# A change to a kernel

A Trainium2 kernel in raw Bass. Each change is traced through the code before it is run; then its result is given, and at the end why.

## The inputs

From the reference program:

~~~python
kernel_name = 'mk_conv_preact_d2_conv_nhwc192_r2_d35baf'
~~~

The reference program's inputs, by name, type and shape:

~~~text
x: float32 [2, 128, 128, 96]
L0_conv_w_qkv: float32 [1, 1, 96, 288]
L0_conv_b_qkv: float32 [288]
L0_conv_w_dw: float32 [3, 3, 1, 288]
L0_conv_b_dw: float32 [288]
L0_conv_temperature: float32 [1, 4, 1, 1]
L0_conv_w_out: float32 [1, 1, 96, 96]
L0_conv_b_out: float32 [96]
~~~

## The kernel

This version passes the check below. Parts that the changes do not touch are left out, as marked.

~~~python
from contextlib import ExitStack
import concourse.bass as bass
from concourse import mybir
ALU = mybir.AluOpType
ACT = mybir.ActivationFunctionType
X = mybir.AxisListType.X
F32 = mybir.dt.float32
F16 = mybir.dt.float16
BF16 = mybir.dt.bfloat16
I32 = mybir.dt.int32
U32 = mybir.dt.uint32
P = 128
B, H, W, C = 2, 128, 128, 96
# ... lines 14 to 16 left out
GN = 32
GC = C // GN
TAPS = [(dy, dx) for dy in range(3) for dx in range(3)]
WSCALE = 1024.0
PLANE = W * C
MG = 16
MC = 8
KK = 9
MR = MC * KK
HM, WM = W - 2, C - 2
# ... lines 27 to 31 left out
QROWS = 32
NQ = H // QROWS
CK = 3 * MC
CW = 5 * CK
# ... lines 36 to 39 left out
class Count:
    def __init__(self, eng, sem):
        self.eng, self.sem, self.n = eng, sem, 0
    def done(self, ins):
        self.n += 1
        ins.then_inc(self.sem, 1)
        return self.n
    def then_wait(self, ins):
        self.eng.wait_ge(self.sem, self.done(ins))
def chunk_stats(nc, img, row, stats, q, groups):
    for g in groups:
        last = nc.vector.bn_stats(stats[:, g, bass.ds(q, 1), :].rearrange("p a s -> p (a s)"),
                                  img[:, bass.ds(row, QROWS), GC * g:GC * g + GC])
    return last
def group_stats_local(nc, c, stats, part, dev):
    parts = stats[:].rearrange("p g q (e s) -> p g (q e) s", s=3)
    m, v = parts[:, :, :, 1], parts[:, :, :, 2]
    c.then_wait(nc.vector.tensor_reduce(part[:, 0, :], m, X, ALU.add))
    nc.vector.tensor_reduce(part[:, 1, :], v, X, ALU.add)
    c.then_wait(nc.vector.tensor_scalar(part[:, 0, :], part[:, 0, :], 0.5 / NQ, None, ALU.mult))
    c.then_wait(nc.vector.tensor_tensor(dev[:], m, part[:, 0, :].unsqueeze(2).to_broadcast([P, GN, 2 * NQ]),
                                        ALU.subtract))
    c.then_wait(nc.vector.tensor_tensor(dev[:], dev[:], dev[:], ALU.mult))
    c.then_wait(nc.vector.tensor_reduce(part[:, 2, :], dev[:], X, ALU.add))
    c.then_wait(nc.vector.scalar_tensor_tensor(part[:, 1, :], part[:, 2, :], float(QROWS * GC // 2),
                                               part[:, 1, :], ALU.mult, ALU.add))
    c.then_wait(nc.vector.tensor_scalar(part[:, 1, :], part[:, 1, :], 1.0 / (H * GC), None, ALU.mult))
def group_stats(nc, dve, c, stats, dev, part, ps, mom, ready, summed, rooted):
    group_stats_local(nc, c, stats, part, dev)
    c.then_wait(nc.vector.tensor_copy(part[:, 3, :], part[:, 0, :]))
# ... lines 70 to 72 left out
    c.then_wait(nc.vector.tensor_tensor(part[:, 0, :], part[:, 0, :], mom[:, 0, :], ALU.subtract))
    c.then_wait(nc.vector.tensor_tensor(part[:, 0, :], part[:, 0, :], part[:, 0, :], ALU.mult))
    c.then_wait(nc.vector.tensor_tensor(part[:, 1, :], part[:, 1, :], part[:, 0, :], ALU.add))
# ... lines 76 to 83 left out
def group_stats_root(nc, act, k, ps, mom, summed, rooted):
    act.wait_ge(summed, 2)
    nc.scalar.activation(mom[:, 1, :], ps[:, 1, :], ACT.Sqrt, bias=k["eps"][:, 0:1]).then_inc(rooted, 1)
STACKS, STACKS_C = 4, 9
def stack_weights(eng, hi, lo, wa, wb, wc, sem, sem_c):
    def move(dst, src, sem):
        eng.dma_start(dst, src).then_inc(sem, 16)
    by_dx = lambda t, lines, dx: t[lines].rearrange("p (a b) o -> p a b o", b=3)[:, :, dx, :]
    move(wa[0:C], hi[0:C], sem)
    move(wa[C:P], hi[0:32], sem)
    move(wb[0:C], lo[0:C], sem)
    move(wb[C:P], hi[32:64], sem)
    for dx in range(3):
        move(wc[32 * dx:32 * dx + 32], by_dx(hi, slice(64, C), dx), sem_c)
        move(wc[C + dx:C + dx + 1], by_dx(hi, slice(C, CV), dx), sem_c)
        move(wc[C + 3 + dx:C + 4 + dx], by_dx(lo, slice(C, CV), dx), sem_c)
def prepare(nc, k, ins, x, img):
    with ExitStack() as ctx:
        sb = lambda n, s, d: ctx.enter_context(nc.sbuf_tensor(n, s, d))
        sem = lambda n: ctx.enter_context(nc.semaphore(n))
# ... lines 104 to 112 left out
        weights_in = sem("weights_in")
        x_in = [sem(f"x_in{q}") for q in range(NQ)]
        zeroed, pooled, made, rounded, turned, dve_own, split, stacked, stacked_c = (
            sem(n) for n in ("pre_zeroed", "pre_pooled", "pre_made", "pre_rounded", "pre_turned", "pre_dve",
# ... lines 117 to 119 left out
        def _(sp):
# ... lines 121 to 141 left out
        def _(pool):
# ... lines 143 to 164 left out
            nc.gpsimd.affine_select(k["group_planes"][:, :], k["group_planes"][:, :], [[1, P]],
                                    ALU.is_ge, 0.0, base=0, channel_multiplier=-MC).then_inc(zeroed, 1)
# ... lines 167 to 171 left out
            nc.gpsimd.affine_select(k["same_block"][:, :], k["same_block"][:, :], [[MC, KK], [0, MC]],
                                    ALU.is_ge, 0.0, base=MC - 1, channel_multiplier=-1).then_inc(pooled, 1)
        @block.vector
        def _(dve):
            c = Count(dve, dve_own)
            dve.wait_ge(pooled, 1)
            nc.vector.tensor_scalar(k["minus_ident"][:, :], k["ident"][:, :], -1.0, None, ALU.mult)
# ... lines 179 to 181 left out
            nc.vector.tensor_reduce(k["own"][:, :], k["ident"][0:MR, 0:MR].rearrange("p (j d) -> p d j", d=MC), X,
                                    ALU.add)
            c.then_wait(nc.vector.tensor_scalar(plane_i[:, :], plane_i[:, :], MC - 1, None, ALU.bitwise_and))
# ... lines 185 to 220 left out
        def _(act):
            act.wait_ge(made, 1)
            nc.scalar.activation(wqk_hi[:], w_full[:, :, 0:2 * C], ACT.Copy, scale=WSCALE).then_inc(rounded, 1)
        @block.tensor
        def _(pe):
# ... lines 226 to 231 left out
ATT_SEMS = ("stat_ready", "stat_summed", "stat_rooted", "a_dve", "padded", "ones_made", "ones_in", "turned",
# ... lines 233 to 236 left out
def attention(nc, b, k, x, img, x1_dram, x1_out, sems):
# ... lines 238 to 241 left out
    with ExitStack() as ctx:
        sb = lambda n, s, d: ctx.enter_context(nc.sbuf_tensor(f"{n}{b}", s, d))
# ... lines 244 to 249 left out
        part = sb("part", [P, 4, GN], F32)
# ... lines 251 to 270 left out
        (stat_ready, stat_summed, stat_rooted, dve_own, padded, ones_made, ones_in, turned, normed, hi_done, lo_done,
         mom_row, mom_col, conv_done, qk_lo, gram_done, gram_out, att, att_pe, att_act, wf_split, wf_in,
         outs, evac, sq_made, sq_added,
         ones_below, wfc_in) = (
            sems[n] for n in ATT_SEMS[:28])
        rows_ready = [sems[f"rows_ready{j}"] for j in range(2)]
        parts_in = [sems[f"parts_in{j}"] for j in range(2)]
        flat = lambda t: t.rearrange("p y x -> p (y x)")
        block = ctx.enter_context(nc.Block())
        @block.sync
        def _(sp):
            def load_rows(u, s, first=False):
                if b == 0:
                    return
                if not first:
                    sp.wait_ge(turned, u - 1)
                sp.dma_start(img[:, bass.ds(u * 4, 4), :], x[b][:, bass.ds(u * 4, 4), :]
                             ).then_inc(rows_ready[s], 16)
            def spread(u, s):
# ... lines 290 to 292 left out
                sp.dma_start(flat(xb[0:C])[:, rows], flat(xa[0:C])[:, rows]).then_inc(parts_in[s], 16)
                sp.dma_start(flat(xa[C:P])[:, rows], lo(0, 0)).then_inc(parts_in[s], 16)
                sp.dma_start(flat(xb[C:P])[:, rows], lo(1, 0)).then_inc(parts_in[s], 16)
                for dx in range(3):
                    sp.dma_start(flat(xc[32 * dx:32 * dx + 32])[:, bass.ds(u * (4 * PADW) + PADW, 4 * PADW - dx)],
                                 lo(2, dx)).then_inc(parts_in[s], 16)
            load_rows(0, 0, True)
            load_rows(1, 1, True)
            def shift_ones(first, end, sem_):
                for j in range(1, 6):
                    sp.dma_start(flat(xc[C + j:C + j + 1])[:, first:end],
                                 flat(xc[C:C + 1])[:, first + j % 3:end + j % 3]).then_inc(sem_, 16)
# ... lines 305 to 320 left out
            for q in range(NQ):
                sp.wait_ge(evac, (q + 1) * (QROWS // 4))
                rows = slice(QROWS * q, QROWS * q + QROWS)
                sp.dma_start(x1_dram[:, QROWS * C * q:QROWS * C * (q + 1)],
                             img[:, rows, :].rearrange("p a c -> p (a c)")).then_inc(x1_out, 16)
        @block.gpsimd
        def _(pool):
# ... lines 328 to 363 left out
        def _(dve):
# ... lines 365 to 372 left out
            def norm(u, s, first=False):
# ... lines 374 to 377 left out
                nc.vector.tensor_scalar(z[:, s, :], ps_w[0:C, s, :], mom_t[:, 0:1], mom_t[:, 1:2], ALU.subtract,
                                        ALU.mult).then_inc(normed, 1)
# ... lines 380 to 403 left out
            dve.wait_ge(gram_out, 1)
# ... lines 405 to 411 left out
            c.then_wait(nc.vector.tensor_tensor(small[:, 6:7], small[:, 5:6], k["temp"][:, :], ALU.mult))
# ... lines 413 to 417 left out
            c.then_wait(nc.vector.tensor_scalar(small[:, 8:9], small[:, 7:8], -1.0, None, ALU.mult))
# ... lines 419 to 421 left out
            c.then_wait(nc.vector.tensor_scalar(probs[:, :], probs[:, :], small[:, 10:11], None, ALU.mult))
# ... lines 423 to 429 left out
            def add_rows(u, s):
                dve.wait_ge(outs, u + 1)
                rows = img[:, bass.ds(u * 4, 4), :]
                nc.vector.scalar_tensor_tensor(rows, ps[s][:, 0:4 * C].rearrange("p (y c) -> p y c", c=C),
                                               1.0 / WSCALE, rows, ALU.mult, ALU.add).then_inc(evac, 1)
# ... lines 435 to 444 left out
            c.then_wait(chunk_stats(nc, img, H - QROWS, k["stats"], NQ - 1, range(GN)))
        @block.scalar
        def _(act):
# ... lines 448 to 475 left out
            nc.scalar.activation(gram[:, :], ps_g[0][0:C, 0:3 * C], ACT.Copy).then_inc(gram_out, 1)
            act.wait_ge(gram_done, PAIRS + 2)
            nc.scalar.activation(small[:, 2:4], ps_g[1][0:C, 0:2], ACT.Sqrt, scale=float(P)).then_inc(att_act, 1)
# ... lines 479 to 488 left out
            nc.scalar.activation(wf_hi[:], wf[:], ACT.Copy, scale=WSCALE).then_inc(att_act, 1)
        @block.tensor
        def _(pe):
# ... lines 492 to 497 left out
                    last = nc.tensor.transpose(ps_w[0:C, s, r * W:r * W + W], img[:, 4 * u + r, :], k["ident"][:, :])
                last.then_inc(turned, 1)
            def conv(bank, y, rows, wa, wb, wc, n, sem_):
# ... lines 501 to 514 left out
            def grams(u, s):
                pe.wait_ge(qk_lo, u + 1)
                for r in range(2):
                    q = lambda j: qk[:, s, r, j * C:j * C + C]
                    mm = lambda out, a, c_: nc.tensor.matmul(out, a, c_, start=False, stop=False,
                                                             skip_group_check=True)
# ... lines 521 to 530 left out
                last = nc.tensor.matmul(ps[0][0:C, j:j + 1], mom_c[0:1, j, :], k["ident"][0:1, 0:1], start=True,
                                        stop=True)
            last.then_inc(mom_col, 1)
            nc.tensor.matmul(ps_g[0][0:C, 0:3 * C], k["zeros"][:, 0:C], k["zeros"][:, 0:3 * C], start=True,
                             stop=False, skip_group_check=True)
# ... lines 536 to 564 left out
            nc.tensor.matmul(ps_g[0][0:C, 0:3 * C], k["zeros"][:, 0:C], k["zeros"][:, 0:3 * C], start=False,
                             stop=True, skip_group_check=True).then_inc(gram_done, 1)
# ... lines 567 to 573 left out
            nc.tensor.transpose(ps[0][0:C, 0:C], sc[:, :], k["ident"][0:C, 0:C]).then_inc(att_pe, 1)
# ... lines 575 to 582 left out
            def conv_out(u, s, first=False):
                if not first:
                    pe.wait_ge(evac, u - 1)
                conv(ps[s], u * 4, 4, wfa, wfb, wfc, C, outs)
            nc.tensor.matmul(ps[0][:, 0:4 * C], k["zeros"][:, 0:P], k["zeros"][:, 0:4 * C], start=True, stop=False,
                             skip_group_check=True)
            pe.wait_ge(wf_in, 16 * STACKS)
            mm = lambda r, a, w: nc.tensor.matmul(ps[0][:, r * C:r * C + C], a, w, start=False, stop=False,
                                                  skip_group_check=True)
            for r in range(4):
                for t, (dy, dx) in enumerate(TAPS):
                    mm(r, xa[:, r + dy, dx:dx + W], wfa[:, t, :])
                    mm(r, xb[:, r + dy, dx:dx + W], wfb[:, t, :])
            pe.wait_ge(wfc_in, 16 * STACKS_C)
            for r in range(4):
                for dy in range(3):
                    mm(r, xc[:, r + dy, 0:W], wfc[:, dy, :])
            nc.tensor.matmul(ps[0][:, 0:4 * C], k["zeros"][:, 0:P], k["zeros"][:, 0:4 * C], start=False, stop=True,
                             skip_group_check=True).then_inc(outs, 1)
            conv_out(1, 1, True)
            for u in range(2, UNITS):
# ... lines 604 to 611 stand in the diff
    PIECES = C // PIECE
    UNITS = C // 2
    PER_PIECE = PIECE // 2
    PER_CHUNK = CHUNK // 2
    BLOCKS = 31
    XP = W + 2
    TCOLS = MG * COLS * CK
    LAG = 2
    with ExitStack() as ctx:
        sb = lambda n, s, d: ctx.enter_context(nc.sbuf_tensor(f"{n}{b}", s, d))
# ... lines 622 to 627 stand in the diff
        g_turn = sb("g_turn", [MR, MG, MR], F32)
        g_all = sb("g_all", [MR, MG, MR], F32)
        blk = sb("blk", [MR, MG, MC], F32)
        tmp = sb("tmp", [MR, MG, MC], F32)
        d2 = sb("d2", [MR, MG, MC], F32)
        mn = sb("mn", [MR, MG], F32)
        nnt = sb("nnt", [MG, MR], F32)
        eq2 = sb("eq2", [MG, MR], F32)
        sel = sb("sel", [MG, 6, KK], F32)
        block_picks = sb("block_picks", [MG, 3, KK], F32)
        both = sb("both", [P, 2, 3, KK], F32)
        bank = [ctx.enter_context(nc.psum_tensor(f"ps_m{j}_{b}", [P, 512], F32)) for j in range(8)]
# ... lines 640 to 646 stand in the diff
        half = lambda j, h: split[j % 2][:, h, 0:W, :]
        six = lambda t: t[:].bitcast(F16)[0:HM, 0:6 * P].rearrange("p (j g c) -> p j g c", g=MG, c=MC)
        def columns(t, col):
            v = t[0:HM, 0:TCOLS].rearrange("p (g j c) -> p j g c", g=MG, c=MC)
            return v[:, 3 * col:3 * col + 6]
        def places(u):
            q = min(u // PER_CHUNK, C // CHUNK - 1)
            at = [(q, 2 * u - CHUNK * q)]
            return ([(q - 1, CHUNK)] if u == PER_CHUNK * q and q > 0 else []) + at
        block = ctx.enter_context(nc.Block())
        @block.sync
        def _(sp):
# ... lines 659 to 665 stand in the diff
                             img[:, rows, :].rearrange("p a c -> p (a c)")).then_inc(f_out, 16)
            sp.wait_ge(f_out, 16 * NQ)
        @block.gpsimd
        def _(pool):
            for s in range(2):
                nc.gpsimd.memset(split[s][:, :, W:XP, :].rearrange("p h x c -> p h (x c)"), 0.0).then_inc(cleared, 1)
                nc.gpsimd.memset(turned_hi[s][0:HM, TCOLS:TCOLS + MC], 0.0).then_inc(cleared, 1)
            for j in range(PIECES):
                pool.wait_ge(hi_done, j + 1)
                nc.gpsimd.tensor_tensor(half(j, 1), piece(j), half(j, 0), ALU.subtract).then_inc(lo_done, 1)
        @block.scalar
        def _(act):
            group_stats_root(nc, act, k, sums(), mom, summed, rooted)
            def high(j):
# ... lines 680 to 682 left out
                nc.scalar.activation(half(j, 0), piece(j), ACT.Copy).then_inc(hi_done, 1)
# ... lines 684 to 696 left out
            for j in (0, 2):
                act.wait_ge(chunk_done, C // CHUNK + j // 2)
                nc.scalar.activation(g_half[:, 4 * j:4 * j + 4, :], acc[j][0:CW, 0:4 * CW]
                                     .rearrange("p (g r) -> p g r", r=CW), ACT.Copy
                                     ).then_inc(gram_out2 if j == 2 else gram_out, 1)
            for j in range(3):
                n = min(PER, MG - PER * j)
                act.wait_ge(post_pe, j + 1)
                nc.scalar.activation(g_turn[:, PER * j:PER * j + n, :],
                                     ps_t[j][0:MR, 0:n * MR].rearrange("p (g r) -> p g r", r=MR),
                                     ACT.Copy).then_inc(post_act, 1)
        @block.tensor
        def _(pe):
            group_stats_sums(nc, pe, k, part, sums(), ready, summed)
            for j in range(4):
                nc.tensor.matmul(acc[j][:, 0:4 * CW], k["zeros"][:, 0:P], k["zeros"][:, 0:4 * CW], start=True,
                                 stop=False, skip_group_check=True)
# ... lines 714 to 731 left out
            def gram(m, groups=range(MG)):
# ... lines 733 to 737 left out
                for g in groups:
                    a = (g * COLS + at) * CK
                    for t in (turned_hi[s], turned_lo[s]):
                        last = nc.tensor.matmul(acc[g // 4][:, CW * (g % 4):CW * (g % 4) + CW],
                                                turned_hi[s][0:HM, a:a + P], t[0:HM, a:a + CW], start=False, stop=False,
                                                skip_group_check=True)
# ... lines 744 to 746 left out
            def last_column():
                pe.wait_ge(out_hi, UNITS)
                pe.wait_ge(out_lo, UNITS)
                for j in range(3):
                    nc.tensor.matmul(ps_t[j][0:MR, 0:PER * MR], k["zeros"][:, 0:MR], k["zeros"][:, 0:PER * MR],
                                     start=True, stop=False, skip_group_check=True)
                for g in range(MG):
                    a = (g * COLS + WM - 1 - (C - CHUNK)) * CK
                    out = ps_t[g // PER][0:MR, (g % PER) * MR:(g % PER) * MR + MR]
                    for t in (turned_hi[1], turned_lo[1]):
                        nc.tensor.matmul(out.rearrange("r (p i j) -> r p i j", i=3, j=3), t[0:HM, a:a + MR],
                                         turned_hi[1][0:HM, a:a + MR].rearrange("x (j i p) -> x p i j", i=3, j=3),
                                         start=False, stop=False, skip_group_check=True)
            m = 0
            for u in range(UNITS):
                turn(u)
                while m < BLOCKS and first_need(m) <= u - LAG:
# ... lines 764 to 769 left out
            for g in range(MG):
                if g in (0, 8):
                    pe.wait_ge(gram_out if g == 0 else gram_out2, 2)
                for j in range(3):
                    last = nc.tensor.matmul(ps_t[g // PER][0:MR, (g % PER) * MR:(g % PER) * MR + MR],
                                            g_half[:, g, CK * j:CK * j + MR], k["order3"][:, j, :],
                                            start=False, stop=(j == 2), skip_group_check=True)
                if g % PER == PER - 1 or g == MG - 1:
                    last.then_inc(post_pe, 1)
            order = k["order3"][0:MR, 0, :]
            for g in range(MG):
                if g % PER == 0:
                    pe.wait_ge(post_act, g // PER + 1)
# ... lines 783 to 785 left out
                if g % PER == PER - 1 or g == MG - 1:
                    last.then_inc(post_pe, 1)
            nc.tensor.matmul(ps_a[0][0:MR, 0:MG * MC], k["ident"][0:MR, 0:MR],
                             k["own_big"][:].rearrange("p g d -> p (g d)"), start=True, stop=False)
            pe.wait_ge(pick_pe, 1)
            nc.tensor.matmul(ps_a[0][0:MR, 0:MG * MC], k["same_block"][:, :],
                             tmp[:].rearrange("p g d -> p (g d)"), start=False, stop=True).then_inc(post_pe, 1)
            pe.wait_ge(pick_pe, 2)
            nc.tensor.transpose(ps_a[1][0:MG, 0:MR], mn[:, :], k["ident"][0:MR, 0:MR]).then_inc(post_pe, 1)
            pe.wait_ge(picks, 1)
            nc.tensor.matmul(ps_s[:, 0:3 * KK], k["group_planes"][:, :],
                             block_picks[:].rearrange("g v j -> g (v j)"), start=True, stop=True
                             ).then_inc(picks_spread, 1)
        @block.vector
        def _(dve):
            c = Count(dve, own)
            group_stats(nc, dve, c, k["stats"], k["dev"], part, sums(), mom, ready, summed, rooted)
            def norm(j):
                for g in range(PIECE // GC * j, PIECE // GC * (j + 1)):
                    fg = img[:, :, GC * g:GC * g + GC]
                    last = nc.vector.tensor_scalar(fg, fg, mom[:, 0, g:g + 1], mom[:, 1, g:g + 1], ALU.subtract,
                                                   ALU.mult)
                last.then_inc(normed, 1)
            def out(u):
                dve.wait_ge(turn_lo, u + 1)
                for q, col in places(u):
                    if q >= 2:
                        dve.wait_ge(chunk_done, q - 1)
# ... lines 814 to 819 stand in the diff
            for u in range(UNITS):
# ... lines 821 to 826 stand in the diff
                                      .rearrange("p (g r) -> p g r", r=CW)).then_inc(gram_out2 if j == 3 else gram_out, 1)
            for j in range(3):
                n = min(PER, MG - PER * j)
                third = slice(PER * j, PER * j + n)
                dve.wait_ge(post_pe, 3 + j + 1)
                c.then_wait(nc.vector.tensor_tensor(
                    g_all[:, third, :], ps_t[j][0:MR, 0:n * MR].rearrange("p (g r) -> p g r", r=MR),
                    k["same_block"][:, :].unsqueeze(1).to_broadcast([MR, n, MR]), ALU.mult))
                last = nc.vector.tensor_reduce(blk[:, third, :], g_all[:, third, :]
                                               .rearrange("p g (j d) -> p g d j", d=MC), X, ALU.add)
            c.then_wait(last)
            own8 = k["own"][:, :].unsqueeze(1).to_broadcast([MR, MG, MC])
            iota8 = k["iota_less"][0:MR, 0:MC].unsqueeze(1).to_broadcast([MR, MG, MC])
            c.then_wait(nc.vector.tensor_tensor(tmp[:], blk[:], own8, ALU.mult))
            dve.sem_inc(pick_pe, 1)
            dve.wait_ge(post_pe, 7)
            c.then_wait(nc.vector.scalar_tensor_tensor(
                d2[:], blk[:], -2.0, ps_a[0][0:MR, 0:MG * MC].rearrange("p (g d) -> p g d", d=MC), ALU.mult, ALU.add))
            c.then_wait(nc.vector.tensor_reduce(mn[:, :], d2[:], X, ALU.min))
            c.then_wait(nc.vector.tensor_tensor(d2[:], d2[:], mn[:, :].unsqueeze(2).to_broadcast([MR, MG, MC]),
                                                ALU.is_equal))
            c.then_wait(nc.vector.tensor_tensor(tmp[:], iota8, d2[:], ALU.mult))
            c.then_wait(nc.vector.tensor_reduce(mn[:, :], tmp[:], X, ALU.min))
            dve.sem_inc(pick_pe, 1)
            dve.wait_ge(post_pe, 8)
# ... lines 852 to 856 left out
            c.then_wait(nc.vector.tensor_reduce(u, nnt[:, :].rearrange("p (j d) -> p j d", d=MC), X, ALU.max))
            c.then_wait(nc.vector.tensor_tensor(eq2[:, :].rearrange("p (j d) -> p j d", d=MC),
                                                nnt[:, :].rearrange("p (j d) -> p j d", d=MC),
                                                u.unsqueeze(2).to_broadcast([MG, KK, MC]), ALU.is_equal))
            c.then_wait(nc.vector.tensor_reduce(cm, eq2[:, :].rearrange("p (j d) -> p j d", d=MC), X, ALU.add))
# ... lines 862 to 864 left out
            c.then_wait(nc.vector.scalar_tensor_tensor(ku, ge, -float(KK), t1, ALU.mult, ALU.add))
            c.then_wait(nc.vector.scalar_tensor_tensor(cu, ge, -1.0, jj, ALU.add, ALU.add))
            c.then_wait(nc.vector.tensor_scalar(t1, ku, 3.0, None, ALU.is_ge))
            c.then_wait(nc.vector.tensor_scalar(t2, ku, 6.0, None, ALU.is_ge))
            c.then_wait(nc.vector.tensor_tensor(kui, t1, t2, ALU.add))
            c.then_wait(nc.vector.scalar_tensor_tensor(in_plane, kui, float(C - 3), ku, ALU.mult, ALU.add))
            dve.sem_inc(picks, 1)
            dve.wait_ge(picks_spread, 1)
            c.then_wait(nc.vector.tensor_tensor(
                both[:], ps_s[:, 0:3 * KK].rearrange("p (v j) -> p v j", j=KK)
# ... lines 875 to 887 stand in the diff
        near = sb("near", [P, SLOTS, NR * C], F32)
# ... lines 889 to 937 stand in the diff
            return slice(a, a + (last_row(i) - first_row(i)) * C + WM)
        out_p = out[b].rearrange("y x c -> y (x c)")
        block = ctx.enter_context(nc.Block())
        @block.sync
# ... lines 942 to 954 stand in the diff
                             ).then_inc(stored[i % SLOTS], 16)
            if b + 1 < B:
                for s_ in gram_sems.values():
# ... lines 958 to 988 stand in the diff
                sp.wait_ge(stored[j], 16 * (N // SLOTS))
        @block.gpsimd
        def _(pool):
            def gather(i, second):
                s = i % SLOTS
                pool.indirect_dma_start(
                    (near2 if second else near)[:, s, run(i)], None, f_dram.rearrange("y (e o) -> (y e) o", o=1),
                    bass.IndirectOffsetOnAxis(ap=index[:, second, i:i + 1], axis=0)
                ).then_inc((near2_in if second else near_in)[s], 16)
            nc.gpsimd.memset(near[:, 0, 0:2 * C], 0.0).then_inc(edged, 1)
            pool.wait_ge(indexed, 1)
# ... lines 1000 to 1014 stand in the diff
            pick = k["pick"]
            c.then_wait(nc.vector.scalar_tensor_tensor(offset[:, :], pick[:, :, 0], float(PLANE), pick[:, :, 1],
                                                       ALU.mult, ALU.add))
            nc.vector.tensor_tensor(index[:], offset[:, :].unsqueeze(2).to_broadcast([P, 2, N]),
                                    k["row_base"][:, :].unsqueeze(1).to_broadcast([P, 2, N]), ALU.add
                                    ).then_inc(indexed, 1)
            c.then_wait(nc.vector.tensor_scalar(scale[:, :], k["second_block"][:, :], pick[:, 1, 2:3], None,
                                                ALU.mult))
# ... lines 1023 to 1037 stand in the diff
                v = x1c[:, i % SLOTS, :].rearrange("p (m c) -> p m c", c=BR * C)
                nc.vector.tensor_tensor(v, v, acc[i % 2][:, :, 0:BR * C], ALU.add).then_inc(out_ready, 1)
            def own_patches(i):
                s = i % SLOTS
                dve.wait_ge(fc_in[s], 16 * (i // SLOTS + 1))
                dve.wait_ge(x1_in[s], 16 * (i // SLOTS + 1))
                fv = fc[:, s, :].rearrange("p (r c) -> p r c", c=C)
                xv = x1c[:, s, :].rearrange("p (r c) -> p r c", c=C)
                top, end = (2 if i == 0 else 0), (R - 2 if i == N - 1 else R)
                rows = [(slice(top, end), 3.0)]
                rows += [(slice(r, r + 1), r + 1.0) for r in range(top)]
                rows += [(slice(r, r + 1), float(R - r)) for r in range(end, R)]
                for r, in_rows in rows:
                    for cols, in_cols in ((slice(2, C - 2), 3.0), (slice(0, C, C - 1), 1.0),
                                          (slice(1, C - 1, C - 3), 2.0)):
# ... lines 1053 to 1120 stand in the diff
    ins = dict(w_qkv=w_qkv, b_qkv=b_qkv, w_dw=w_dw, b_dw=b_dw, temperature=temperature, w_out=w_out, b_out=b_out)
    with ExitStack() as ctx:
        sb = lambda n, s, d: ctx.enter_context(nc.sbuf_tensor(n, s, d))
        k = dict(
            ident=sb("ident", [P, P], F32), minus_ident=sb("minus_ident", [P, P], BF16),
            zeros=sb("zeros_k", [P, 4 * CW], BF16), mean_ones=sb("mean_ones", [P, P], F32),
            eps=sb("eps", [P, 1], F32), plus_round=sb("plus_round", [P, 1], F32),
            minus_round=sb("minus_round", [P, 1], F32), group_planes=sb("group_planes", [MG, P], F32),
            own_block=sb("own_block", [P, 2, KK], F32), pick=sb("pick", [P, 2, 3], F32),
            same_head=sb("same_head", [C, C], F32), same_block=sb("same_block", [MR, MR], F32),
            order3=sb("order3", [CW, 3, MR], F32), ident16=sb("ident16", [P, P], F16), own=sb("own8", [MR, MC], F32), iota=sb("iota", [P, 32], F32),
            group_base=sb("group_base", [P, 1], F32), plane_f=sb("plane_f", [P, 1], F32),
            iota_less=sb("iota_less", [P, KK], F32), own_big=sb("own_big", [MR, MG, MC], F32),
# ... lines 1134 to 1136 left out
            stats=sb("stats", [P, GN, NQ, 6], F32), dev=sb("dev", [P, GN, 2 * NQ], F32),
            wv_t=sb("wv_t", [C, KK, CV], F32),
        )
        x1_out = [ctx.enter_context(nc.semaphore(f"x1_out{b}")) for b in range(B)]
        gram_sems = {n: ctx.enter_context(nc.semaphore(n)) for n in GRAM_SEMS}
        att_sems = {n: ctx.enter_context(nc.semaphore(n)) for n in ATT_SEMS}
        for b in range(B):
            with nc.sbuf_tensor(f"img{b}", [P, H, C], F32) as img:
# ... lines 1145 to 1152 stand in the diff
    import numpy as np
    import concourse.bacc as bacc
    from concourse import mybir as my
    from concourse.bass_utils import run_bass_kernel_spmd
    nc = bacc.Bacc("TRN2", target_bir_lowering=False, num_devices=1)
    arrays, args = {}, []
    for name in _INS:
# ... lines 1160 to 1162 left out
    out = nc.dram_tensor("out_0", (B, H, W, C), F32, kind="ExternalOutput").ap()
# ... lines 1164 to 1166 left out
~~~

## The check

Each version is built for the chip and then run in the instruction-level simulator with its race detector on. The run must end, and the outputs must be finite and agree with the reference within bounds. A version can fail by a data race, a semaphore race, a deadlock, NaN or inf, wrong values, a read of memory that it has not written, or a refusal by the build. The simulator fills memory that was never written with NaN and refuses most reads of bytes that still belong to an earlier tile.

## Change 1, to the kernel above

~~~diff
--- before.py
+++ after.py
@@ -604,8 +604,8 @@
                 conv_out(u, u % 2)
 GRAM_SEMS = ("m_ready", "m_summed", "m_rooted", "m_dve", "m_cleared", "m_normed", "m_hi", "m_lo", "turned_h", "turned_l",
              "out_h", "out_l", "chunk_done", "f_out", "grams_out", "post_pe", "post_act", "picks", "picks_spread",
-             "pick_pe", "grams_out2")
-def motif_grams(nc, b, k, img, f_dram, x1_out, att_sems, sems):
+             "pick_pe", "grams_out2", "next_in", "next_stats")
+def motif_grams(nc, b, k, img, x_after, f_dram, x1_out, att_sems, sems):
     CHUNK = 24
     COLS = CHUNK + 2
     PIECE = 12
@@ -622,6 +622,7 @@
         split = [sb(f"split{s}_", [P, 2, XP, PIECE], F16) for s in range(2)]
         turned_hi = [sb(f"turned_hi{s}_", [P, TCOLS + 8], F16) for s in range(2)]
         turned_lo = [sb(f"turned_lo{s}_", [P, TCOLS + 8], F16) for s in range(2)]
+        x_next = sb("x_next", [P, QROWS, C], F32) if x_after is not None else None
         part = sb("m_part", [P, 4, GN], F32)
         mom = sb("m_mom", [P, 2, GN], F32)
         g_half = sb("g_half", [CW, MG, CW], F32)
@@ -640,7 +641,8 @@
         acc, ps_hi, ps_lo = bank[0:4], bank[4:6], bank[6:8]
         ps_s, ps_t, ps_a = bank[7], bank[4:7], bank[0:2]
         (ready, summed, rooted, own, cleared, normed, hi_done, lo_done, turn_hi, turn_lo, out_hi, out_lo, chunk_done,
-         f_out, gram_out, post_pe, post_act, picks, picks_spread, pick_pe, gram_out2) = (sems[n] for n in GRAM_SEMS)
+         f_out, gram_out, post_pe, post_act, picks, picks_spread, pick_pe, gram_out2, next_in,
+         next_stats) = (sems[n] for n in GRAM_SEMS)
         PER = 6
         sums = lambda: ps_s[:, 0:2 * GN].rearrange("p (a g) -> p a g", g=GN)
         piece = lambda j: img[:, :, PIECE * j:PIECE * j + PIECE]
@@ -659,7 +661,16 @@
             if b + 1 < B:
                 for s_ in att_sems.values():
                     sp.sem_clear(s_)
+            def load_next(q):
+                if x_after is not None:
+                    if q > 0:
+                        sp.wait_ge(next_stats, q)
+                    sp.dma_start(x_next[:], x_after[:, QROWS * q:QROWS * q + QROWS, :]).then_inc(next_in, 16)
+            load_next(0)
+            load_next(1)
             sp.wait_ge(normed, PIECES)
+            for q in range(2, NQ):
+                load_next(q)
             for q in range(NQ):
                 rows = slice(QROWS * q, QROWS * q + QROWS)
                 sp.dma_start(f_dram[:, QROWS * C * q:QROWS * C * (q + 1)],
@@ -814,6 +825,14 @@
                     last = nc.vector.tensor_scalar(columns(turned_lo[q % 2], col), six(ps_lo[u % 2]), 2.0, None,
                                                    ALU.mult)
                 last.then_inc(out_lo, 1)
+            def next_share(u):
+                q, first = u // PER_CHUNK, GN * (u % PER_CHUNK) // PER_CHUNK
+                if x_after is not None:
+                    if u % PER_CHUNK == 0:
+                        dve.wait_ge(next_in, 16 * (q + 1))
+                    last = chunk_stats(nc, x_next, 0, k["stats"], q, range(first, GN * (u % PER_CHUNK + 1) // PER_CHUNK))
+                    if u % PER_CHUNK == PER_CHUNK - 1:
+                        last.then_inc(next_stats, 1)
             dve.wait_ge(x1_out, 16 * NQ)
             norm(0)
             norm(1)
@@ -821,6 +840,7 @@
                 if u % PER_PIECE == 0 and u // PER_PIECE + 2 < PIECES:
                     norm(u // PER_PIECE + 2)
                 out(u)
+                next_share(u)
             for j in (1, 3):
                 dve.wait_ge(chunk_done, C // CHUNK + j // 2)
                 nc.vector.tensor_copy(g_half[:, 4 * j:4 * j + 4, :], acc[j][0:CW, 0:4 * CW]
@@ -875,13 +895,13 @@
                 .unsqueeze(1).to_broadcast([P, 2, 3, KK]),
                 k["own_block"][:].unsqueeze(2).to_broadcast([P, 2, 3, KK]), ALU.mult))
             c.then_wait(nc.vector.tensor_reduce(k["pick"][:], both[:], X, ALU.add))
-def motif_terms(nc, b, k, x, f_dram, x1_dram, out, gram_sems):
+def motif_terms(nc, b, k, f_dram, x1_dram, out, gram_sems):
     R = SLAB
     N = SLABS
     SLOTS = 4
     NR = R + 2
     BR = 4
-    PRODS, RNDS = 4, 3
+    PRODS, RNDS = 2, 3
     with ExitStack() as ctx:
         sb = lambda n, s, d: ctx.enter_context(nc.sbuf_tensor(f"{n}{b}", s, d))
         sem = lambda n: ctx.enter_context(nc.semaphore(f"{n}{b}"))
@@ -889,49 +909,28 @@
         near2 = sb("near2", [P, SLOTS, NR * C], F32)
         fc = sb("fc", [P, SLOTS, R * C], F32)
         x1c = sb("x1c", [P, SLOTS, R * C], F32)
-        prod = sb("prod", [P, PRODS, R, WM], F32)
-        rnd_m = sb("rnd_m", [P, 2, R, WM], F32)
-        rnd = sb("rnd", [P, RNDS, R, WM], F32)
-        over = sb("over", [P, 2, R, WM], BF16)
-        if b + 1 < B:
-            x_next = sb("x_next", [P, 2 * QROWS, C], F32)
-            next_in = [sem(f"next_in{j}_") for j in range(2)]
-            next_stats = sem("next_stats")
+        prod = sb("prod", [P, PRODS, 2, R, WM], F32)
+        rnd = sb("rnd", [P, RNDS, 2, R, WM], F32)
+        over = sb("over", [P, 2, 2, R, WM], BF16)
         offset = sb("offset", [P, 2], F32)
         scale = sb("scale", [P, KK], F32)
         index = sb("index", [P, 2, N], I32)
         acc = [ctx.enter_context(nc.psum_tensor(f"acc{s}_{b}", [P, R // BR, 512], F32)) for s in range(2)]
-        (own, scaled, indexed, edged, prod_v, prod_p, rm_done, rnd_done, over_done, acc_done, out_ready,
+        (own, scaled, indexed, edged, prod_done, rm_done, rnd_done, over_done, acc_rnd, acc_over, out_ready,
          fold) = (
-            sem(n) for n in ("t_dve", "scaled", "indexed", "edged", "prod_v", "prod_p", "rm_done",
-                             "rnd_done", "over_done", "acc_done", "out_ready", "fold"))
+            sem(n) for n in ("t_dve", "scaled", "indexed", "edged", "prod_done", "rm_done", "rnd_done", "over_done",
+                             "acc_rnd", "acc_over", "out_ready", "fold"))
         stored, near_in, near2_in, fc_in, x1_in = ([sem(f"{n}{j}_") for j in range(SLOTS)]
                                                    for n in ("stored", "near_in", "near2_in", "fc_in", "x1_in"))
-        moved = [sem(f"moved{s}_") for s in range(2)]
-        steps = [(2 * m + s, sh) for m in range(N // 2) for sh in range(KK) for s in range(2)]
-        number = {st: n for n, st in enumerate(steps)}
-        on_pool = [False for i, sh in steps]
-        STATS_PER, STATS_AT, LOAD_AT = 13, 19, 7
-        after = {i: number[(i, KK - 1)] + 1 for i in range(N)}
+        moved = sem("moved")
+        steps = [(m, sh) for m in range(N // 2) for sh in range(KK)]
         last_row = lambda i: min(R * i + R - 1, HM - 1)
-        def product_made(eng, n):
-            eng.wait_ge(prod_p if on_pool[n] else prod_v, sum(p == on_pool[n] for p in on_pool[:n + 1]))
-        def product_inputs(eng, n):
-            i, sh = steps[n]
-            s = i % SLOTS
-            if sh == 0:
-                eng.wait_ge(near_in[s], 16 * (i // SLOTS + 1))
-                eng.wait_ge(fc_in[s], 16 * (i // SLOTS + 1))
-                eng.wait_ge(edged, 2 if i == N - 1 else 1)
-            else:
-                eng.wait_ge(moved[i % 2], 16 * (8 * (i // 2) + sh))
-            if n >= PRODS:
-                eng.wait_ge(over_done, n - PRODS + 1)
+        flat = lambda t: t.rearrange("p s r c -> p (s r c)")
         def product(vec, n):
-            i, sh = steps[n]
-            s, (dy, dx) = i % SLOTS, TAPS[sh]
-            fv = fc[:, s, :].rearrange("p (r c) -> p r c", c=C)[:, :, dx:dx + WM]
-            nv = near[:, s, :].rearrange("p (r c) -> p r c", c=C)[:, 2 - dy:2 - dy + R, 0:WM]
+            m, sh = steps[n]
+            s, (dy, dx) = 2 * m % SLOTS, TAPS[sh]
+            fv = fc[:, s:s + 2, :].rearrange("p s (r c) -> p s r c", c=C)[:, :, :, dx:dx + WM]
+            nv = near[:, s:s + 2, :].rearrange("p s (r c) -> p s r c", c=C)[:, :, 2 - dy:2 - dy + R, 0:WM]
             return vec.tensor_tensor(prod[:, n % PRODS], fv, nv, ALU.mult)
         def run(i):
             a = (first_row(i) - (R * i - 2)) * C
@@ -942,13 +941,6 @@
         def _(sp):
             def load_rows(dst, src, i, sem_):
                 sp.dma_start(dst[:, i % SLOTS, :], src[:, R * i * C:(R * i + R) * C]).then_inc(sem_[i % SLOTS], 16)
-            def load_next(q, piece):
-                cols, slot = QROWS // 4, QROWS * (q % 2)
-                if q >= 2 and piece == 0:
-                    sp.wait_ge(next_stats, q - 1)
-                sp.dma_start(x_next[:, slot + cols * piece:slot + cols * (piece + 1), :],
-                             x[b + 1][:, QROWS * q + cols * piece:QROWS * q + cols * (piece + 1), :]
-                             ).then_inc(next_in[q % 2], 16)
             def store(i):
                 sp.wait_ge(out_ready, i + 1)
                 sp.dma_start(out_p[:, R * i * C:(R * i + R) * C], x1c[:, i % SLOTS, :]
@@ -958,31 +950,32 @@
                     sp.sem_clear(s_)
             for i in range(2):
                 load_rows(fc, f_dram, i, fc_in)
-            for n, (i, sh) in enumerate(steps):
+            for n, (m, sh) in enumerate(steps):
+                pair = (2 * m, 2 * m + 1)
                 if sh >= 1:
                     if sh == 1:
-                        sp.wait_ge(near2_in[i % SLOTS], 16 * (i // SLOTS + 1))
-                    product_made(sp, n - 2)
-                    sp.dma_start(near[MC - sh:P:MC, i % SLOTS, run(i)], near2[MC - sh:P:MC, i % SLOTS, run(i)]
-                                 ).then_inc(moved[i % 2], 16)
-                if sh == 5 and i + 2 < N:
-                    if i >= 2:
-                        product_made(sp, number[(i - 2, KK - 1)])
-                        product_made(sp, number[(i - 2, KK - 2)])
-                        if b == 1:
+                        for i in pair:
+                            sp.wait_ge(near2_in[i % SLOTS], 16 * (i // SLOTS + 1))
+                    sp.wait_ge(prod_done, n)
+                    for i in pair:
+                        sp.dma_start(near[MC - sh:P:MC, i % SLOTS, run(i)], near2[MC - sh:P:MC, i % SLOTS, run(i)]
+                                     ).then_inc(moved, 16)
+                if sh == 2 and m == 0:
+                    for i in pair:
+                        load_rows(x1c, x1_dram, i, x1_in)
+                if sh == 3 and m >= 1:
+                    for i in pair:
+                        store(i - 2)
+                if sh == 5 and 2 * m + 2 < N:
+                    for i in pair:
+                        if m >= 1 and b == 1:
                             sp.wait_ge(fold, i - 1)
-                    load_rows(fc, f_dram, i + 2, fc_in)
-                if i >= 2 and sh == 2:
-                    store(i - 2)
-                if sh == 2 and i < 2:
-                    load_rows(x1c, x1_dram, i, x1_in)
-                q, part = (n - LOAD_AT) // STATS_PER, (n - LOAD_AT) % STATS_PER
-                if b + 1 < B and 0 <= q < NQ and part in (0, 3, 6, 9):
-                    load_next(q, part // 3)
-                if sh == 4 and i + 2 < N:
-                    if i >= 2:
-                        sp.wait_ge(stored[(i + 2) % SLOTS], 16 * ((i + 2) // SLOTS))
-                    load_rows(x1c, x1_dram, i + 2, x1_in)
+                        load_rows(fc, f_dram, i + 2, fc_in)
+                if sh == 7 and 2 * m + 2 < N:
+                    for i in pair:
+                        if m >= 1:
+                            sp.wait_ge(stored[(i + 2) % SLOTS], 16 * ((i + 2) // SLOTS))
+                        load_rows(x1c, x1_dram, i + 2, x1_in)
             for i in range(N - 2, N):
                 store(i)
             for j in range(SLOTS):
@@ -1000,15 +993,13 @@
             for second in range(2):
                 gather(0, second)
                 gather(1, second)
-            for n, (i, sh) in enumerate(steps):
-                if sh in (1, 3) and i + 2 < N:
-                    product_made(pool, n)
-                    if sh == 1 and i + 2 == N - 1:
-                        nc.gpsimd.memset(near[:, (i + 2) % SLOTS, R * C:NR * C], 0.0).then_inc(edged, 1)
-                    gather(i + 2, sh // 2)
-                if on_pool[n]:
-                    product_inputs(pool, n)
-                    product(nc.gpsimd, n).then_inc(prod_p, 1)
+            for m in range(N // 2 - 1):
+                for sh, second in ((1, 0), (3, 1)):
+                    pool.wait_ge(prod_done, KK * m + sh)
+                    for i in (2 * m + 2, 2 * m + 3):
+                        if i == N - 1 and second == 0:
+                            nc.gpsimd.memset(near[:, i % SLOTS, R * C:NR * C], 0.0).then_inc(edged, 1)
+                        gather(i, second)
         @block.vector
         def _(dve):
             c = Count(dve, own)
@@ -1023,15 +1014,27 @@
             nc.vector.scalar_tensor_tensor(scale[:, :], k["first_part"][:, :], pick[:, 0, 2:3], scale[:, :],
                                            ALU.mult, ALU.add).then_inc(scaled, 1)
             dve.wait_ge(scaled, 1)
+            def make(n):
+                m, sh = steps[n]
+                if sh == 0:
+                    for i in (2 * m, 2 * m + 1):
+                        dve.wait_ge(near_in[i % SLOTS], 16 * (i // SLOTS + 1))
+                        dve.wait_ge(fc_in[i % SLOTS], 16 * (i // SLOTS + 1))
+                    dve.wait_ge(edged, 2 if m == N // 2 - 1 else 1)
+                else:
+                    dve.wait_ge(moved, 32 * (8 * m + sh))
+                if n >= PRODS:
+                    dve.wait_ge(over_done, n - PRODS + 1)
+                product(nc.vector, n).then_inc(prod_done, 1)
             def overshoot(n):
                 sh = steps[n][1]
                 dve.wait_ge(rnd_done, n + 1)
                 if n >= 2:
-                    dve.wait_ge(acc_done, n - 1)
-                nc.vector.scalar_tensor_tensor(over[:, n % 2], prod[:, n % PRODS], scale[:, sh:sh + 1],
-                                               rnd[:, n % RNDS], ALU.mult, ALU.is_lt).then_inc(over_done, 1)
+                    dve.wait_ge(acc_over, 2 * (n - 1))
+                nc.vector.scalar_tensor_tensor(flat(over[:, n % 2]), flat(prod[:, n % PRODS]), scale[:, sh:sh + 1],
+                                               flat(rnd[:, n % RNDS]), ALU.mult, ALU.is_lt).then_inc(over_done, 1)
             def finish(i):
-                dve.wait_ge(acc_done, after[i])
+                dve.wait_ge(acc_over, 2 * KK * (i // 2 + 1) - 1 + i % 2)
                 dve.wait_ge(x1_in[i % SLOTS], 16 * (i // SLOTS + 1))
                 if b == 1:
                     dve.wait_ge(fold, i + 1)
@@ -1053,68 +1056,58 @@
                         last = nc.vector.scalar_tensor_tensor(xv[:, r, cols], fv[:, r, cols], in_rows * in_cols,
                                                               xv[:, r, cols], ALU.mult, ALU.add)
                 last.then_inc(fold, 1)
-            def stats_share(n):
-                q, part = (n - STATS_AT) // STATS_PER, (n - STATS_AT) % STATS_PER
-                if 0 <= q < NQ:
-                    if part == 0:
-                        dve.wait_ge(next_in[q % 2], 64 * (q // 2 + 1))
-                    groups = range(GN * part // STATS_PER, GN * (part + 1) // STATS_PER)
-                    last = chunk_stats(nc, x_next, QROWS * (q % 2), k["stats"], q, groups)
-                    if part == STATS_PER - 1:
-                        last.then_inc(next_stats, 1)
-            LAG = 2
-            for n in range(len(steps) + LAG):
-                if n < len(steps) and not on_pool[n]:
-                    product_inputs(dve, n)
-                    product(nc.vector, n).then_inc(prod_v, 1)
-                if n >= LAG:
-                    overshoot(n - LAG)
-                    i, sh = steps[n - LAG]
-                    if i >= 2 and sh == 0:
-                        finish(i - 2)
-                    if b == 1 and sh == 3:
-                        own_patches(i)
-                if b + 1 < B and n < len(steps):
-                    stats_share(n)
+            for n, (m, sh) in enumerate(steps):
+                make(n)
+                if n >= 1:
+                    overshoot(n - 1)
+                if sh == 0 and m >= 1:
+                    finish(2 * m - 2)
+                    finish(2 * m - 1)
+                if b == 1 and sh in (4, 6):
+                    own_patches(2 * m + sh // 2 - 2)
+            overshoot(len(steps) - 1)
             finish(N - 2)
             finish(N - 1)
-            if b + 1 < B:
-                dve.wait_ge(next_stats, NQ)
         @block.scalar
         def _(act):
             act.wait_ge(scaled, 1)
-            for n, (i, sh) in enumerate(steps):
-                product_made(act, n)
-                if n >= 2:
-                    act.wait_ge(rnd_done, n - 1)
-                nc.scalar.activation(rnd_m[:, n % 2], prod[:, n % PRODS], ACT.Identity,
-                                     bias=k["plus_round"][:, 0:1], scale=scale[:, sh:sh + 1]).then_inc(rm_done, 1)
+            for n, (m, sh) in enumerate(steps):
+                act.wait_ge(prod_done, n + 1)
+                if n >= RNDS:
+                    act.wait_ge(acc_rnd, n - RNDS + 1)
+                    act.wait_ge(over_done, n - RNDS + 1)
+                r = flat(rnd[:, n % RNDS])
+                nc.scalar.activation(r, flat(prod[:, n % PRODS]), ACT.Identity, bias=k["plus_round"][:, 0:1],
+                                     scale=scale[:, sh:sh + 1]).then_inc(rm_done, 1)
                 act.wait_ge(rm_done, n + 1)
-                if n >= RNDS:
-                    act.wait_ge(acc_done, n - RNDS + 1)
-                nc.scalar.activation(rnd[:, n % RNDS], rnd_m[:, n % 2], ACT.Identity,
-                                     bias=k["minus_round"][:, 0:1]).then_inc(rnd_done, 1)
+                nc.scalar.activation(r, r, ACT.Identity, bias=k["minus_round"][:, 0:1]).then_inc(rnd_done, 1)
         @block.tensor
         def _(pe):
-            for n, (i, sh) in enumerate(steps):
+            def place(s, m, dx):
+                return acc[s][:, m, 0:BR * C].rearrange("p (r c) -> p r c", c=C)[:, :, dx:dx + WM]
+            for n, (m, sh) in enumerate(steps):
                 dx = TAPS[sh][1]
-                bank = acc[i % 2]
-                if sh == 0:
-                    if i >= 2:
-                        pe.wait_ge(out_ready, i - 1)
-                    for m in range(R // BR):
-                        nc.tensor.matmul(bank[:, m, 0:BR * C], k["zeros"][:, 0:P], k["zeros"][:, 0:BR * C],
-                                         start=True, stop=False, skip_group_check=True)
-                o = lambda m: bank[:, m, 0:BR * C].rearrange("p (r c) -> p r c", c=C)[:, :, dx:dx + WM]
-                pe.wait_ge(rnd_done, n + 1)
-                for m in range(R // BR):
-                    nc.tensor.matmul(o(m), k["ident"][:, :], rnd[:, n % RNDS, BR * m:BR * m + BR, :], start=False,
-                                     stop=False, skip_group_check=True)
+                for s in range(2):
+                    if sh == 0:
+                        if m >= 1:
+                            pe.wait_ge(out_ready, 2 * m - 1 + s)
+                        for j in range(R // BR):
+                            nc.tensor.matmul(acc[s][:, j, 0:BR * C], k["zeros"][:, 0:P], k["zeros"][:, 0:BR * C],
+                                             start=True, stop=False, skip_group_check=True)
+                    if s == 0:
+                        pe.wait_ge(rnd_done, n + 1)
+                    for j in range(R // BR):
+                        last = nc.tensor.matmul(place(s, j, dx), k["ident"][:, :],
+                                                rnd[:, n % RNDS, s, BR * j:BR * j + BR, :], start=False,
+                                                stop=False, skip_group_check=True)
+                last.then_inc(acc_rnd, 1)
                 pe.wait_ge(over_done, n + 1)
-                for m in range(R // BR):
-                    last = nc.tensor.matmul(o(m), k["minus_ident"][:, :], over[:, n % 2, BR * m:BR * m + BR, :],
-                                            start=False, stop=(sh == KK - 1), skip_group_check=True)
-                last.then_inc(acc_done, 1)
+                for s in range(2):
+                    for j in range(R // BR):
+                        last = nc.tensor.matmul(place(s, j, dx), k["minus_ident"][:, :],
+                                                over[:, n % 2, s, BR * j:BR * j + BR, :],
+                                                start=False, stop=(sh == KK - 1), skip_group_check=True)
+                    last.then_inc(acc_over, 1)
 def build(nc, x, w_qkv, b_qkv, w_dw, b_dw, temperature, w_out, b_out, out):
     f_dram = [nc.dram_tensor(f"f_planes{b}", (H, PLANE), F32).ap() for b in range(B)]
     x1_dram = [nc.dram_tensor(f"x1_planes{b}", (H, PLANE), F32).ap() for b in range(B)]
@@ -1145,8 +1138,8 @@
                 if b == 0:
                     prepare(nc, k, ins, x, img)
                 attention(nc, b, k, x, img, x1_dram[b], x1_out[b], att_sems)
-                motif_grams(nc, b, k, img, f_dram[b], x1_out[b], att_sems, gram_sems)
-            motif_terms(nc, b, k, x, f_dram[b], x1_dram[b], out, gram_sems)
+                motif_grams(nc, b, k, img, x[b + 1] if b + 1 < B else None, f_dram[b], x1_out[b], att_sems, gram_sems)
+            motif_terms(nc, b, k, f_dram[b], x1_dram[b], out, gram_sems)
 _INS = ["x", "L0_conv_w_qkv", "L0_conv_b_qkv", "L0_conv_w_dw", "L0_conv_b_dw", "L0_conv_temperature",
         "L0_conv_w_out", "L0_conv_b_out"]
 def kernel(**inputs):
~~~

### Trace

1. The hunks, in order:
 - `GRAM_SEMS` gains `next_in` and `next_stats`. `motif_grams` gains `x_after`.
 - `x_next` `[P, QROWS, C]` F32 becomes an SBUF tensor of `motif_grams` when `x_after` is given.
 - The semaphore unpacking is extended by the two names.
 - SP of `motif_grams`: `load_next(0)`, `load_next(1)`, then `wait_ge(normed, PIECES)`, then `load_next(2)` and `load_next(3)`, then the `f_dram` stores.
 - DVE of `motif_grams`: `next_share(u)` writes `k["stats"]` and reads `x_next`, called after each `out(u)`.
 - `motif_terms`: the input `x`, its `x_next`, `rnd_m` and the per-slab steps go. `prod`, `rnd` and `over` hold pairs of slabs. `PRODS` is 2. New semaphores are `prod_done`, `acc_rnd`, `acc_over` and one `moved`.
 - SP, Pool, DVE, ACT and PE of `motif_terms` are rewritten over `(m, sh)`.
 - `build` passes `x[b + 1]` to `motif_grams` for b = 0 and None for b = 1.

2. Names and space. The tuple adds two names at the end of `GRAM_SEMS` and the unpacking adds the same two in the same order: 23 against 23. `x_next` takes 32*96*4 = 12288 bytes per partition. Does `motif_grams` still fit? `img` is 49152. `split` is 2*6240 = 12480. TCOLS = 16*26*24 = 9984, so the four `turned` tensors are 4*19984 = 79936. With CW = 120 and MR = 72, the smaller tensors come to about 20 KB (`g_half` 7680, `g_turn` and `g_all` 4608 each, the rest small). The sum with `x_next` is near 174 KB, and the printed constants add some 13 KB. That is well below about 208 KiB, so growth here is not a refusal.

3. Space in `motif_terms`. For slab height R, `prod` keeps its size, since 4*R*WM equals 2*2*R*WM. `rnd_m` (2*R*94*4) goes, `rnd` grows by 3*R*94*4 and `over` by 2*R*94*2. The net growth is 752*R bytes, or 1128*R minus 752*R plus 376*R. At R = 8 this is 6016 and at R = 16 it is 12032, against the removed 24576 bytes of the old `x_next` for b = 0. The peak falls. PSUM `acc` is unchanged. Closed.

4. Operand legality. `bn_stats` reads a `[P, 32, 3]` view of `x_next`, the same shape as the view of `img` at row H - QROWS. In `product`, two slots, R rows and WM columns make three free dims after the partition, and the output is contiguous. `flat` merges contiguous dims of `[P, 2, R, WM]`. The PE operand `rnd[:, n % RNDS, s, BR * j:BR * j + BR, :]` has 4*94 = 376 columns, under 512. No illegal operand shows.

5. Is the single `x_next` overwritten while it is read? Load q waits `sp.wait_ge(next_stats, q)`. The increment comes from the last `bn_stats` of unit u = 12q - 1, behind the earlier reads on an in-order queue. Load 1 is also issued only after share 0 passed `wait_ge(next_in, 16)`, so two loads never share `next_in` in flight, the case the DMA page of the Trainium skill warns of. No race there. `group_stats` comes earlier on DVE, with waited reductions after its stats reads.

6. Does each load get issued in time? PIECES = 96 // 12 = 8, UNITS = 48, PER_PIECE = 6, PER_CHUNK = 24 // 2 = 12, NQ = 4. By hand on DVE:
 - Before the loop: `norm(0)`, `norm(1)`; `normed` = 2.
 - u = 0: `norm(2)`, `out(0)`, then `next_share(0)` waits `next_in` >= 16. `load_next(0)` has no wait, so it is met.
 - u = 6: `norm(3)`. u = 11: share of q = 0 ends and `next_stats` = 1, which frees `load_next(1)`.
 - u = 12: `norm(4)`, then `next_in` >= 32 is met by load 1.
 - u = 18: `norm(5)`. u = 23: `next_stats` = 2.
 - u = 24: 24 // 6 + 2 = 6, so `norm(6)` runs and `normed` = 7. Then `out(24)`, then `next_share(24)` has q = 2 and waits `next_in` >= 48.

7. Who supplies the third 16? It is `load_next(2)`, which stands on SP after `sp.wait_ge(normed, PIECES)`, that is `normed` >= 8. The printed increments of `normed` are one per `norm(j)`, through `last.then_inc(normed, 1)`. The eighth is `norm(7)`, reached when u // 6 + 2 = 7, at u = 30. DVE must first pass `next_share(24)`. SP thus waits for `normed` = 8 with the value at 7, and DVE waits for `next_in` = 48 with the value at 32. Each is ahead of the other's release in its own in-order stream.

8. Can something else break the cycle? `x_after` is `x[1]` for b = 0, so the waits are real. The attention semaphore `normed` is another one; here the name unpacks to `m_normed`. `next_in` is incremented only inside `load_next`. ACT and Pool of this block increment `hi_done` and `lo_done`, not `normed`. The left-out lines between the ends of the DVE loop do not exist: the diff prints the loop body whole. The cycle stands on every schedule. The norm schedule is two pieces ahead of the units, and at u = 24 that covers only pieces 0 to 6.

9. The units before it: does `out(u)` stall earlier? It uses `turn_lo` and `chunk_done` as before. SP's wait before the `f_dram` stores already existed and nothing before unit 24 depends on those stores. The first units proceed as before, so the stop falls at u = 24 of image 0.

10. `motif_terms`, briefly. Product n waits `moved` >= 32*(8m + sh); each move step adds two DMAs of 16, for 8 steps a pair, so the full total is awaited. SP issues them after `prod_done` >= n, when product n - 1 has finished reading `near`. `make(n)` waits `over_done` >= n - 1 and `overshoot(n - 2)` precedes it on DVE, so two `prod` slots suffice. ACT reuses `rnd` after `acc_rnd` and `over_done` reach n - 2, which covers both readers. `finish(i)` waits 18*(i // 2 + 1) - 1 + i % 2 on `acc_over`; for i = 0 that is 17, slab 0's last increment, and for i = 1 it is 18. The counts hold.

11. Weighing: the build has no visible refusal, and the accesses before unit 24 are ordered. The circular wait between SP's `wait_ge(normed, 8)` and DVE's `wait_ge(next_in, 48)` is certain and comes in the first image, before `motif_terms` is ever entered. The forecast is a hang.

Verdict before the run: it deadlocks (chance of passing: 3 in 100).

### Result

The version deadlocked.

~~~text
DeadlockException: Deadlock detected!
simulate(): machine quiescent with 44 timeline(s) still parked — deadlock:
  core 0 I-7492: parked on SemWait { wait: SyncWait { sync_type: semaphore, id: 107, ant_name: Some("m_normed"), wait_mode: sem_ge_imm, wait_value: Some(8), wait_reg: None }, receive_overhead_ns: 0 }
  core 0 I-7520: parked on SemWait { wait: SyncWait { sync_type: semaphore, id: 108, ant_name: Some("m_hi"), wait_mode: sem_ge_imm, wait_value: Some(7), wait_reg: None }, receive_overhead_ns: 35 }
  core 0 I-7606: parked on SemWait { wait: SyncWait { sync_type: semaphore, id: 110, ant_name: Some("turned_h"), wait_mode: sem_ge_imm, wait_value: Some(29), wait_reg: None }, receive_overhead_ns: 4 }
  core 0 I-8630: parked on SemWait { wait: SyncWait { sync_type: semaphore, id: 113, ant_name: Some("out_l"), wait_mode: sem_ge_imm, wait_value: Some(26), wait_reg: None }, receive_overhead_ns: 29 }
[cut]
~~~

## Trying a fix

Step 7 found this fault: I-7492, parked on `m_normed` for 8, is the wait of SP before `load_next(2)`. The DVE wait for `next_in` 48 is not among the printed lines. Load 2 must precede that wait; load 3, first awaited at u = 36, may stay behind it.

~~~diff
--- before.py
+++ after.py
@@ -669,6 +669,7 @@
             load_next(0)
             load_next(1)
+            load_next(2)
             sp.wait_ge(normed, PIECES)
-            for q in range(2, NQ):
+            for q in range(3, NQ):
                 load_next(q)
             for q in range(NQ):
~~~

Load 2 needs only `next_stats` = 2, given at u = 23, so DVE passes u = 24 and reaches `norm(7)` at u = 30. Load 3 then needs `next_stats` = 3 from u = 35, before its share at u = 36. Every load still follows the last read of `x_next`, and space is unchanged. The main risk is a hidden fault in the rewritten `motif_terms`, or the fourth `next_stats` increment, which no wait counts before the clear. Chance of passing: 84 in 100.

The patched version passed the check.

The pass confirms that issuing load 2 ahead of the `normed` wait cures the cycle, and that the rewritten `motif_terms` and the uncounted fourth `next_stats` increment pass the check; the patched version was not run on a chip. It gives up no part of the change: `norm(7)` at u = 30 precedes the `next_stats` = 3 that load 3 needs. "Every load still follows the last read" is too wide: load 0 has no earlier read.

## Why change 1 failed

The deciding rule comes from the code: two in-order streams each hold the other's release behind their own wait. Before the change, the `normed` wait on SP held back only the `f_dram` stores, and DVE awaited none of SP's later lines on its way to `norm(7)`. The Trainium skill names an unsatisfiable set of semaphore waits as a cause of hangs, so a chip would hang too. That was not run.

The trace in hindsight. The forecast was right. Step 7 decided it, from the counts of step 6.

Step 8 said of ACT and Pool "not `normed`", although part of ACT's code is left out. The result settles it: `m_normed` stays below 8. Step 9's stop at u = 24 is supported by the parked wait on `out_l` for 26, which fits 25 completed `out` calls, u = 0 to 24.

The failing run ended before `motif_terms`, so it tests nothing in step 10. The patched version contains that same code and passed, which agrees with step 10.

To carry over. When loads are added to an in-order queue around an existing wait, and the engine that satisfies that wait now also consumes the loads, count both semaphores at each consumer wait. Every load needed before the awaited increment must be issued ahead of the wait.
